# A change to a kernel

A Trainium2 kernel in Tile for eight cores. Each change is traced through the code before it is run; then its result is given, and at the end why.

## The inputs

From the reference program:

~~~python
kernel_name = 'mk_decoder_preln_d1_seqx_r2_029c3d'
~~~

The reference program's inputs, by name, type and shape, before any split over the cores:

~~~text
x: bfloat16 [4, 1024, 512]
ctx_1024: bfloat16 [4, 1024, 512]
L0_attn_Wqkv: bfloat16 [512, 1536]
L0_attn_bqkv: bfloat16 [1536]
L0_attn_Wout: bfloat16 [512, 512]
L0_attn_bout: bfloat16 [512]
L0_xattn_wq: bfloat16 [512, 512]
L0_xattn_bq: bfloat16 [512]
L0_xattn_wk: bfloat16 [512, 512]
L0_xattn_bk: bfloat16 [512]
L0_xattn_wv: bfloat16 [512, 512]
L0_xattn_bv: bfloat16 [512]
L0_xattn_wo: bfloat16 [512, 512]
L0_xattn_bo: bfloat16 [512]
L0_xattn_pos_bias: bfloat16 [1024, 1024]
L0_xattn_gamma: bfloat16 [512]
L0_xattn_beta: bfloat16 [512]
L0_xattn_w1: bfloat16 [512, 2048]
L0_xattn_b1: bfloat16 [2048]
L0_xattn_w2: bfloat16 [2048, 512]
L0_xattn_b2: bfloat16 [512]
L0_ffn_w1: bfloat16 [2048, 512]
L0_ffn_conv_w: bfloat16 [2048, 1, 3]
L0_ffn_conv_b: bfloat16 [2048]
L0_ffn_w2: bfloat16 [512, 2048]
~~~

## The kernel

This version passes the check below. Parts that the changes do not touch are left out, as marked.

~~~python
import math
import numpy as np
import concourse.tile as tile
from concourse import mybir, bass
from concourse.masks import make_identity
from concourse.libnrt import PhysicalAddress, get_dma_mask_from_physical, logical_to_physical_core_id
AF = mybir.ActivationFunctionType
ALU = mybir.AluOpType
AX = mybir.AxisListType
BF = mybir.dt.bfloat16
F16 = mybir.dt.float16
F32 = mybir.dt.float32
E = mybir.EngineType
G8 = [list(range(8))]
NH = 16
# ... lines 16 to 49 left out
def weave(chains, skew):
    n = max(len(c) for c in chains) + skew * (len(chains) - 1)
    for t in range(n):
        for a, c in enumerate(chains):
            i = t - skew * a
            if 0 <= i < len(c) and c[i] is not None:
                c[i]()
# ... lines 57 to 59 left out
def _body(tc, ins, outs):
# ... lines 61 to 63 left out
    pe, dve, act, pool, sp = nc.tensor, nc.vector, nc.scalar, nc.gpsimd, nc.sync
# ... lines 65 to 67 left out
    def mm(out, lhsT, rhs, start, stop, **kw):
        pe.matmul(out, lhsT=lhsT, rhs=rhs, start=start, stop=stop, skip_group_check=True, **kw)
    def p2p(cc, out, in_, sem, arm, rank):
        lg = arm.logical
        ph = logical_to_physical_core_id(lg - lg % 8 + rank, arm.node_id_4)
        tgt = PhysicalAddress.from_phys(ph, node_id=arm.node_id_4)
        cc.remote_dma(out, in_, remote_sem=sem, pid=tgt.pnc, routing_id=tgt.rid,
                      dma_engine_mask=get_dma_mask_from_physical(int(arm) % 128, ph))
    with ExitStack() as top:
        cp = top.enter_context(tc.sbuf_pool(name="const", bufs=1))
        rp0 = top.enter_context(tc.sbuf_pool(name="rp0", bufs=1, side="right"))
        midst = ExitStack()
        mp = midst.enter_context(tc.sbuf_pool(name="mid", bufs=1, side="right"))
# ... lines 81 to 84 left out
        psA = pa.enter_context(tc.psum_pool(name="psA", bufs=1))
# ... lines 86 to 110 left out
        sp.dma_start(out=w1n[:], in_=ins["L0_ffn_w1"].rearrange("(a p) d -> p a d", p=128))
        w2n = mp.tile([128, 4, 256], BF, name="w2n")
        sp.dma_start(out=w2n[:], in_=ins["L0_ffn_w2"].rearrange("(a p) d -> p a d", p=128))
# ... lines 114 to 119 left out
        for hp in range(2):
            load_al(hp)
        ctab = cp.tile([128, 162], F32, name="ctab")
        sp.dma_start(out=ctab[:].rearrange("p (o k) -> p o k", o=1), in_=core_d[:].rearrange("h p k -> p h k")[:, bass.ds(hf_sp, 1), :])
        for hp in range(2, 4):
            load_al(hp)
        wout = mp.tile([128, 4, 512], BF, name="wout")
        sp.dma_start(out=wout[:], in_=ins["L0_attn_Wout"].rearrange("(c p) n -> p c n", p=128))
        pw = mp.tile([128, 4, 3, 128], BF, name="pw")
        pbv = ins["L0_xattn_pos_bias"]
        sp.dma_start(out=pw[:, 0, 0, :], in_=pbv[0:128, 384:512])
        sp.dma_start(out=pw[:, 3, 2, :], in_=pbv[384:512, 512:640])
        for a in range(4):
            lo, hi = max(a - 1, 0), min(a + 1, 3)
            sp.dma_start(out=pw[:, a, lo - a + 1:hi - a + 2, :],
                         in_=pbv[128 * a:128 * a + 128, bass.ds(hf_sp * 512 + 128 * lo, 128 * (hi - lo + 1))])
        xw = {}
        for nm in ("wk", "wq", "wv"):
            xw[nm] = mp.tile([128, 4, 512], BF, name="x_" + nm)
            sp.dma_start(out=xw[nm][:], in_=ins["L0_xattn_" + nm].rearrange("(c p) n -> p c n", p=128))
        ctxt = mp.tile([128, 4, 512], BF, name="ctxt")
        sp.dma_start(out=ctxt[:], in_=ins["ctx_1024"][0].rearrange("(g p) d -> p g d", p=128))
        rows = cp.tile([1, 4, 512], BF, name="rows")
        for k, nm in enumerate(("L0_attn_bout", "L0_xattn_bo", "L0_xattn_b2", "L0_xattn_bv")):
            sp.dma_start(out=rows[:, k, :], in_=ins[nm].rearrange("(o n) -> o n", o=1))
        gb_b = cp.tile([128, 2, 512], BF, name="gb_b")
        for k, nm in enumerate(("gamma", "beta")):
            sp.dma_start(out=gb_b[:, k, :], in_=ins["L0_xattn_" + nm].rearrange("(o n) -> o n", o=1).broadcast_to([128, 512]))
        ones_row = cp.tile([1, 128], BF, name="ones_row")
        dve.memset(ones_row[:], 1.0)
        onesf = cp.tile([128, 128], F32, name="onesf")
        dve.memset(onesf[:], 1.0)
        vpo = ap_.tile([128, 4, NH, 33], BF, name="vpo")
        dve.memset(vpo[:, :, :, 32:33], 1.0)
        vpr = ap_.tile([128, 4, NH, 33], BF, name="vpr")
        vps = ap_.tile([128, 4, NH, 33], BF, name="vps")
        ident32 = cp.tile([128, 128], F32, name="ident32")
        pool.tensor_copy(ident32[:], ident[:])
        mk = mp.tile([128, 3, 128], BF, name="mk")
# ... lines 159 to 161 left out
        def ln_small(src, tag, nb=True):
            d = {}
            def s1():
                d["st"] = cp.tile([128, 6], F32, name="st", bufs=4)
                dve.bn_stats(d["st"][:], src())
            def s2():
                d["mv"] = cp.tile([128, 2], F32, name="mv", bufs=4)
                dve.bn_aggr(d["mv"][:], d["st"][:])
            def s3():
                d["ve"] = cp.tile([128, 1], F32, name="ve", bufs=4)
                dve.tensor_scalar(d["ve"][:], d["mv"][:, 1:2], EPS, None, ALU.add)
                d["rs"] = cp.tile([128, 1], F32, name="rs", bufs=4)
                pool.tensor_tensor(d["rs"][:], d["ve"][:], nhalf[:], ALU.pow)
            def s4():
                if nb:
                    d["nb"] = cp.tile([128, 1], F32, name="nb", bufs=4)
                    dve.scalar_tensor_tensor(d["nb"][:], d["mv"][:, 0:1], -1.0, d["rs"][:], ALU.mult, ALU.mult)
# ... lines 179 to 182 left out
        qT = ap_.tile([128, 4, 512], BF, name="qT")
        def ln1_chain(g):
            d, ch = ln_small(lambda: x_t[:, g, :], "a", nb=False)
            def norm():
                d["xn"] = stp.tile([128, 512], BF, name="xn", bufs=2)
                dve.tensor_scalar(d["xn"][:], x_t[:, g, :], d["mv"][:, 0:1], d["rs"][:], ALU.subtract, ALU.mult)
            def tp():
                pt = d["pt"] = psA.tile([128, 4, 128], BF, name="pt", tag="mm", bufs=2)
# ... lines 191 to 195 left out
        weave([ln1_chain(g) for g in range(4)], 2)
        vcol = cp.tile([128, 60], F32, name="vcol")
        pt = psA.tile([128, 60], BF, name="ptv", tag="mm", bufs=2)
# ... lines 199 to 202 left out
        bvb = cp.tile([128, 4], BF, name="bvb")
        dve.tensor_copy(bvb[:], vcol[:, 8:12])
        def proj(kind, j):
            d = {}
            def a(c0):
                def f():
                    if c0 == 0:
                        d["ps"] = psA.tile([128, 512], F32, name="ps", tag="mm", bufs=2)
                    for c in (c0, c0 + 1):
                        if kind == "v":
                            mm(d["ps"][:], xnT[:, c, 128 * j:128 * j + 128], wqkv[:, c, 1024:1536], c == 0, c == 3)
                        else:
                            o = 512 if kind == "k" else 0
                            mm(d["ps"][:], wqkv[:, c, o + 128 * j:o + 128 * j + 128], xnT[:, c, :], c == 0, c == 3)
                return f
            def e():
                if kind == "v":
                    dve.tensor_copy(vpo[:, j, :, 0:32], d["ps"][:].rearrange("p (h d) -> p h d", h=NH))
                else:
                    o, dst = (4, kTo) if kind == "k" else (0, qT)
                    if kind == "q" and j == 0:
                        act.activation(dst[:, j, :], d["ps"][:], AF.Identity, bias=bqk[:, o + j:o + j + 1])
                    else:
                        dve.tensor_scalar(dst[:, j, :], d["ps"][:], bqk[:, o + j:o + j + 1], None, ALU.add)
# ... lines 227 to 229 left out
        wsum = cp.tile([128, 2], F32, name="wsum")
# ... lines 231 to 233 left out
        wsg = cp.tile([128, 8, 2], F32, name="wsg")
        with tc.collective(replica_groups=G8, shared_outs=[wsg[:]], sems=1, stream="s0") as cc:
            inc = cc.remote_dma_broadcast_einops(wsg[:], wsum[:], remote_sem=cc.sems[0], repeat="R p f -> S p R f")
            cc.wait_inc(cc.sems[0], inc, acquire=[wsg[:]])
        from collections import defaultdict
        sched = defaultdict(list)
        def at(step, *fs):
            sched[step] += fs
        for g in range(4):
            at(g, *proj("v", g))
        for i, (kd, j) in enumerate((("k", 1), ("q", 1), ("k", 2), ("k", 3), ("q", 2), ("q", 3))):
            fs = proj(kd, j)
            st0 = (4, 6, 8, 10, 12, 24)[i]
            at(st0, fs[0])
            at(st0 + 1, fs[1], fs[2])
        def xch(part):
            def f():
                js = slice(2 * part, 2 * part + 2)
                outs_ = [kTr[:, js, :]] + ([vpr[:]] if part == 0 else [])
                with tc.collective(replica_groups=G8, shared_outs=outs_, sems=2, stream="kv%d" % part) as cc:
                    for arm in tc.SwitchCoreId([E.Pool]):
                        r = arm.logical % 8
                        p2p(cc, kTr[:, js, :], kTo[:, js, :], cc.sems[0], arm, r ^ 1)
                        if part == 0:
                            p2p(cc, vpr[:], vpo[:], cc.sems[1], arm, r ^ 1)
                    cc.wait_inc(cc.sems[0], 16, acquire=[kTr[:, js, :]])
# ... lines 260 to 273 stand in the diff
            dve.tensor_reduce(wst[:], wsg[:].rearrange("p r f -> p f r"), AX.X, ALU.add)
        def wq1():
            psw = psA.tile([128, 2], F32, name="psw", tag="mm", bufs=2)
            mm(psw[:], onesf[:], wst[:], True, True)
            dve.tensor_scalar(wmean[:], psw[:], 1.0 / (2048 * 512), 1e-5, ALU.mult, ALU.max)
            dve.reciprocal(winv[:], wmean[:])
        def wq2(k, part):
            def f():
                src = (w1n, w2n)[k][:].rearrange("p a b -> p (a b)")
                if part == 0:
                    wd[k] = mp.tile([128, 1024], F16, name="qt1", bufs=1)
                    dve.tensor_scalar(wd[k][:], src, winv[:, k:k + 1], 1536.0, ALU.mult, ALU.add)
                else:
                    dve.tensor_scalar(src, wd[k][:], 1536.0, -1.0, ALU.subtract, ALU.max)
                    dve.tensor_scalar(src, src, 1.0, None, ALU.min)
            return f
        def wtr(k):
            d = {}
            def a(i):
                def f():
                    if i == 0:
                        d["pt"] = psA.tile([128, 8, 128], BF, name="ptw", tag="mm", bufs=2)
                    for n in range(4 * i, 4 * i + 4):
                        src = w1n[:, n % 2, 128 * (n // 2):128 * (n // 2) + 128] if k == 0 else w2n[:, n % 4, 128 * (n // 4):128 * (n // 4) + 128]
                        pe.transpose(d["pt"][:, n, :], src, ident[:])
                return f
            def e():
                dst = w1s if k == 0 else w2s
                dve.tensor_copy(dst[:].rearrange("p a b -> p (a b)"), d["pt"][:].rearrange("p a b -> p (a b)"))
            return [a(0), a(1), e]
        def wbc():
            with tc.collective(replica_groups=G8, shared_outs=[w1q[:], w2q[:]], sems=1, stream="s1") as cc:
                i1 = cc.remote_dma_broadcast_einops(w1q[:], w1s[:], remote_sem=cc.sems[0], repeat="R p a f -> S p a R f")
                i2 = cc.remote_dma_broadcast_einops(w2q[:], w2s[:], remote_sem=cc.sems[0], repeat="R p a f -> S p R a f")
                cc.wait_inc(cc.sems[0], i1 + i2, acquire=[w1q[:], w2q[:]])
# ... lines 309 to 317 stand in the diff
        cc_t = cp.tile([128, 4], F32, name="cc_t")
        c8 = cp.tile([128, 4, 8], BF, name="c8")
        def ew1():
            for a in range(4):
                pool.tensor_tensor(pw[:, a, :, :], pw[:, a, :, :], mk[:], ALU.mult)
            pool.tensor_scalar(pw[:, 0, 0, :], pw[:, 0, 0, :], ctab[:, 0:1], None, ALU.mult)
            pool.tensor_scalar(pw[:, 3, 2, :], pw[:, 3, 2, :], ctab[:, 1:2], None, ALU.mult)
        def ew2_(a):
            def f():
                dve.tensor_reduce(wmx[:, a:a + 1], pw[:, a, :, :].rearrange("p n j -> p (n j)"), AX.X, ALU.max)
            return f
        def ew2b():
            dve.tensor_scalar(wmx[:], wmx[:], 0.0, -1.0, ALU.max, ALU.mult)
            act.activation(cc_t[:], wmx[:], AF.Exp)
        ew2 = [ew2_(0), ew2_(1), ew2_(2), ew2_(3), ew2b]
        def ew3(a):
            def f():
                act.activation(pw[:, a, :, :], pw[:, a, :, :], AF.Exp, bias=wmx[:, a:a + 1])
                if a == 0:
                    pool.tensor_scalar(pw[:, 0, 0, :], pw[:, 0, 0, :], ctab[:, 0:1], None, ALU.mult)
                if a == 3:
                    pool.tensor_scalar(pw[:, 3, 2, :], pw[:, 3, 2, :], ctab[:, 1:2], None, ALU.mult)
            return f
        def ew4(a):
            d = {}
            def f():
                d["pt"] = psA.tile([128, 3, 128], BF, name="pt3", tag="mm", bufs=2)
                for n in range(3):
                    pe.transpose(d["pt"][:, n, :], pw[:, a, n, :], ident[:])
            def e():
                v = ewT[:, a, 2, :]
                dst = bass.AP(v.tensor, v.offset, [v.ap[0], [256, 3], [1, 128]])
                dve.tensor_copy(dst, d["pt"][:])
            return [f, e]
        def ew5a():
            dve.tensor_tensor(c8[:], ctab[:, 2:34].rearrange("p (a b) -> p a b", a=4), cc_t[:].unsqueeze(2).broadcast_to([128, 4, 8]), ALU.mult)
        def ew5b():
            pt = psA.tile([8, 4, 128], BF, name="pt4", tag="mm", bufs=2)
# ... lines 356 to 358 left out
        ew5 = [ew5a, ew5b]
        rout = cp.tile([1, 512], BF, name="rout")
        convwf = cp.tile([128, 3, 16], F32, name="convwf")
        def misc1a():
            ps = wd["r"] = psA.tile([1, 512], F32, name="psr", tag="mm", bufs=2)
            for c in range(3):
                mm(ps[:], bvb[:, c:c + 1], wout[:, c, :], c == 0, False)
        def misc1b():
            ps = wd["r"]
# ... lines 368 to 370 left out
        misc1 = [misc1a, misc1b]
        dcv = cp.tile([128, 16, 3, 128], BF, name="dcv")
        def dcvf(i):
            def f():
                dve.tensor_scalar(dcv[:, i // 3, i % 3, :], ident[:], convwf[:, i % 3, i // 3:i // 3 + 1], None, ALU.mult)
            return f
        def misc2():
            pt = psA.tile([128, 3, 16], BF, name="ptc", tag="mm", bufs=2)
# ... lines 379 to 381 left out
        def al_rev(hp, g):
            v = al[hp][:, :, 128 * g:128 * g + 512]
            (p0, p1), (h0, h1), _ = v.ap
            return bass.AP(v.tensor, v.offset + 511, [[p0, p1], [h0, h1], [-1, 512]])
        ao = mp.tile([128, 4, 512], BF, name="ao")
        aoT = mp.tile([128, 4, 512], BF, name="aoT")
        isq = 1.0 / math.sqrt(32.0)
# ... lines 389 to 417 stand in the diff
        def aot(c):
            d = {}
            def f():
                d["pt"] = psA.tile([128, 4, 128], BF, name="pta", tag="mm", bufs=2)
                for a in range(4):
                    pe.transpose(d["pt"][:, a, :], ao[:, a, 128 * c:128 * c + 128], ident[:])
            def e():
                dve.tensor_copy(aoT[:, c, :], d["pt"][:].rearrange("p a t -> p (a t)"))
            return [f, e]
        def pv(i):
            hp, sd, g = steps[i]
            if g == 0:
                accs[hp, sd] = psA.tile([128, 4, 2, 33], F32, name="acc%d" % sd, bufs=1)
            acc, v = accs[hp, sd], (vpo, vps)[sd]
            for a in range(4):
                for r in range(2):
                    mm(acc[:, a, r, :], pms[i][:, r, 128 * a:128 * a + 128], v[:, g, 2 * hp + r, :], g == 0 and a == 0 and r == 0, g == 3)
            if g == 3:
                if sd == 0:
                    oss[hp] = ap_.tile([128, 4, 2, 33], F32, name="oS", bufs=5)
                    dve.tensor_copy(oss[hp][:], acc[:])
                else:
                    os_ = oss[hp]
                    tmp = ap_.tile([128, 4, 2, 33], F32, name="tmp", bufs=2)
                    dve.tensor_tensor(tmp[:], acc[:], fq[:, :, 2 * hp:2 * hp + 2].unsqueeze(3).broadcast_to([128, 4, 2, 33]), ALU.mult)
                    dve.tensor_tensor(os_[:], os_[:], tmp[:], ALU.add)
                    rc = ap_.tile([128, 4, 2], F32, name="rc", bufs=2)
                    dve.reciprocal(rc[:], os_[:, :, :, 32])
                    dve.tensor_tensor(ao[:, :, 64 * hp:64 * hp + 64].rearrange("p a (r d) -> p a r d", r=2), os_[:, :, :, 0:32],
# ... lines 447 to 453 stand in the diff
        for i, (hp, sd, g) in enumerate(steps):
            j, r0 = hp // 2, 2 * (hp % 2)
            kk = (kTo, kTr)[sd]
            sc = psA.tile([128, 2, 512], F32, name="sc", bufs=2)
            for r in range(2):
                rr = 32 * (r0 + r)
                mm(sc[:, r, :], kk[rr:rr + 32, j, 128 * g:128 * g + 128], qT[rr:rr + 32, j, :], True, True, tile_position=(rr, 0))
            pr = ap_.tile([128, 2, 512], BF, name="pr", bufs=5)
            act.activation(pr[:], sc[:], AF.Exp, scale=isq)
            for f in sched.pop(i, ()):
                f()
            if sd == 0:
                pm = ap_.tile([128, 2, 512], BF, name="pm", bufs=4)
                dve.tensor_tensor(pm[:], pr[:], al_rev(hp, g), ALU.mult)
                pms[i] = pm
                if g == 3 and hp + 4 < 8:
                    load_al(hp + 4)
# ... lines 471 to 482 left out
        def bank(shape=(128, 512), dt=F32):
            return psB.tile(list(shape), dt, name="mmb", tag="mm", bufs=8)
# ... lines 485 to 487 left out
        bp = af_s.enter_context(tc.sbuf_pool(name="aft", bufs=1, reuse_waits="tile"))
        x1 = late.tile([128, 4, 512], F32, name="x1")
        x2 = late.tile([128, 4, 512], F32, name="x2")
        xqT = late.tile([128, 4, 512], BF, name="xqT")
        w1 = wp.tile([128, 4, 2048], BF, name="w1")
        sp.dma_start(out=w1[:], in_=ins["L0_xattn_w1"].rearrange("(c p) n -> p c n", p=128))
        wo = wp.tile([128, 4, 512], BF, name="wo")
        sp.dma_start(out=wo[:], in_=ins["L0_xattn_wo"].rearrange("(c p) n -> p c n", p=128))
        embT = mp.tile([128, 4, 512], BF, name="embT")
        def op_chain(a):
# ... lines 498 to 500 left out
            def mpre():
                ps = d["ps"] = bank()
# ... lines 503 to 510 left out
            def norm():
                e["xn"] = bp.tile([128, 512], BF, name="xnb", bufs=2)
                act.activation(e["xn"][:], d["ps"][:], AF.Identity, bias=e["nb"][:], scale=e["rs"][:])
            def em():
                e["em"] = bp.tile([128, 512], BF, name="em", bufs=2)
                dve.tensor_tensor(e["em"][:], e["xn"][:], ctxt[:, a, :], ALU.add)
            def tp():
                e["pt"] = bank((128, 4, 128), BF)
                for c in range(4):
                    pe.transpose(e["pt"][:, c, :], e["em"][:, 128 * c:128 * c + 128], ident[:])
            def ev():
# ... lines 522 to 535 stand in the diff
        kmr = cp.tile([128, 4], F32, name="kmr")
        kps = [bank() for m in range(4)]
        for h in range(2):
            hs_ = slice(256 * h, 256 * h + 256)
            for m in range(4):
                for c in range(4):
                    mm(kps[m][:, hs_], xw["wk"][:, c, 128 * m:128 * m + 128], embT[:, c, hs_], h == 0 and c == 0, c == 3)
                if h == 1:
                    dve.tensor_reduce(kmx[:, m:m + 1], kps[m][:], AX.X, ALU.max)
        with tc.collective(replica_groups=G8, shared_outs=[kmr[:]], sems=1, stream="s2") as cc:
            for arm in tc.SwitchCoreId([E.Pool]):
                p2p(cc, kmr[:], kmx[:], cc.sems[0], arm, (arm.logical % 8) ^ 1)
            cc.wait_inc(cc.sems[0], 16, acquire=[kmr[:]])
        sg = bp.tile([128, 4, 512], BF, name="sg")
        bqh = cp.tile([128, 4], F32, name="bqh")
        dve.tensor_scalar(bqh[:], bqx, 0.5, None, ALU.mult)
        oneh = bp.tile([128, 4, 4], BF, name="oneh")
# ... lines 553 to 555 left out
        xe = bp.tile([128, 4, 2, 512], BF, name="xe")
        xh = bp.tile([128, 2, 2, 512], BF, name="xh")
        pool.memset(xh[:], 0.0)
        s8 = bp.tile([8, 2, 512], BF, name="s8")
        for m in range(4):
            ps = bank()
            for c in range(4):
                mm(ps[:], xw["wq"][:, c, 128 * m:128 * m + 128], embT[:, c, :], c == 0, c == 3)
            act.activation(sg[:, m, :], ps[:], AF.Tanh, bias=bqh[:, m:m + 1], scale=0.5)
            dve.tensor_scalar(sg[:, m, :], sg[:, m, :], 0.5, 0.5, ALU.mult, ALU.add)
        BO = (0, 3, 1, 2)
        pvs = {}
        for b in BO:
            ps = pvs[b] = bank()
# ... lines 570 to 572 left out
        km = cp.tile([128, 4], F32, name="km")
        dve.tensor_tensor(km[:], kmx[:], kmr[:], ALU.max)
        dve.tensor_scalar(km[:], km[:], -1.0, None, ALU.mult)
        ekT = bp.tile([128, 4, 512], BF, name="ekT")
        for m in range(4):
            act.activation(ekT[:, m, :], kps[m][:], AF.Exp, bias=km[:, m:m + 1])
        spb = None
        pte = {}
        for b in BO:
            pte[b] = bank((128, 4, 128), BF)
# ... lines 583 to 586 left out
            dve.tensor_tensor(xe[:, b, 0, :], xe[:, b, 1, :], pvs[b][:], ALU.mult)
        with tc.collective(replica_groups=G8, shared_outs=[xh[:]], sems=1, stream="s3") as cc:
            for arm in tc.SwitchCoreId([E.Pool]):
                r = arm.logical % 8
                if r % 2 == 0:
                    p2p(cc, xh[:, 0, :, :], xe[:, 3, :, :], cc.sems[0], arm, r ^ 1)
                else:
                    p2p(cc, xh[:, 1, :, :], xe[:, 0, :, :], cc.sems[0], arm, r ^ 1)
            cc.wait_inc(cc.sems[0], 16, acquire=[xh[:]])
        spb = [bank((4, 512)) for _ in range(2)]
# ... lines 597 to 601 left out
        with tc.collective(replica_groups=G8, shared_outs=[s8[4:8, :, :]], sems=1, stream="s3b") as cc:
            for arm in tc.SwitchCoreId([E.Pool]):
                r = arm.logical % 8
                p2p(cc, s8[4:8, :, :], s8[0:4, :, :], cc.sems[0], arm, r ^ 1)
            cc.wait_inc(cc.sems[0], 16, acquire=[s8[4:8, :, :]])
        for a in range(4):
            pool.tensor_tensor(x1[:, a, :], x1[:, a, :], gb_b[:, 1, :], ALU.add)
        nd = {}
        for k in (1, 0):
            for m in range(4):
                ps = nd[m, k] = bank()
                ms = slice(128 * m, 128 * m + 128)
                for b in range(4):
# ... lines 615 to 621 stand in the diff
                ms = slice(128 * m, 128 * m + 128)
                mm(ps[:, 0:128], xh[:, 0, k, ms], ewT[:, 0, 2, :], False, False)
                mm(ps[:, 384:512], xh[:, 1, k, ms], ewT[:, 5, 0, :], False, False)
# ... lines 625 to 639 stand in the diff
                pe.transpose(pt[:, c, 128 * (a % 2):128 * (a % 2) + 128], src[:, 128 * c:128 * c + 128], ident[:])
        hp_ = {}
        def wo_chain(a):
            ts = slice(128 * a, 128 * a + 128)
            d = {}
            e, ch = ln_small(lambda: d["ps"][:], "c")
            def m0():
                ps = d["ps"] = bank()
                for c in range(4):
                    mm(ps[:], yT[:, c, ts], wo[:, c, :], c == 0, False)
                mm(ps[:], ones_row[:], rows[:, 1, :], False, False)
                for c in range(4):
                    mm(ps[:, 128 * c:128 * c + 128], embT[:, c, ts], ident[:], False, c == 3)
            def norm():
                e["zn"] = wp.tile([128, 512], BF, name="zn", bufs=4)
                act.activation(e["zn"][:], d["ps"][:], AF.Identity, bias=e["nb"][:], scale=e["rs"][:])
            def tp():
                if a % 2 == 0:
                    hp_[a // 2] = bank((128, 4, 256), BF)
                half_t(e["zn"], hp_[a // 2], a)
            def ev():
                if a % 2 == 1:
                    pt = hp_[a // 2]
                    for c in range(4):
                        dst = aT[:, c, 256 * (a // 2):256 * (a // 2) + 256]
                        if c % 2 == 0:
                            dve.tensor_scalar(dst, pt[:, c, :], gam_c[:, c:c + 1], bet_c[:, c:c + 1], ALU.mult, ALU.add)
# ... lines 667 to 673 stand in the diff
        fp1 = ff_s.enter_context(tc.sbuf_pool(name="ff1", bufs=1, reuse_waits="tile"))
        w2 = fp1.tile([128, 16, 512], BF, name="w2")
        sp.dma_start(out=w2[:], in_=ins["L0_xattn_w2"].rearrange("(c p) n -> p c n", p=128))
        h1T = fp1.tile([128, 16, 512], BF, name="h1T")
        for h in range(2):
            hs_ = slice(256 * h, 256 * h + 256)
            for m2 in range(8):
                ps = bank()
                for k in range(2):
                    m = 2 * m2 + k
# ... lines 684 to 689 stand in the diff
        s1536 = cp.tile([128, 1], F32, name="s1536")
        dve.memset(s1536[:], 1536.0)
        def sm1(nm, n=1):
            return cp.tile([128, n], F32, name=nm, bufs=4)
        def f1_chain(a):
            ts = slice(128 * a, 128 * a + 128)
            d = {}
            e, ch = ln_small(lambda: d["ps"][:], "d")
            e2, ch2 = ln_small(lambda: x2[:, a, :], "e", nb=False)
            def m0():
                ps = d["ps"] = bank()
# ... lines 701 to 705 left out
            def norm():
                d["t1"] = fp1.tile([128, 512], BF, name="t1d", bufs=2)
                act.activation(d["t1"][:], d["ps"][:], AF.Identity, bias=e["nb"][:], scale=e["rs"][:])
            def gm():
                d["t2"] = fp1.tile([128, 512], BF, name="t2d", bufs=2)
                dve.tensor_tensor(d["t2"][:], d["t1"][:], gb_b[:, 0, :], ALU.mult)
            def ad():
                dve.tensor_tensor(x2[:, a, :], d["t2"][:], x1[:, a, :], ALU.add)
            def mxn():
                d["mx"] = sm1("mx", 2)
                dve.tensor_reduce(d["mx"][:, 0:1], x2[:, a, :], AX.X, ALU.max)
                dve.tensor_reduce(d["mx"][:, 1:2], x2[:, a, :], AX.X, ALU.min)
            def amx():
                t = d["dd"] = sm1("dd", 2)
                dve.tensor_scalar(t[:], d["mx"][:], e2["mv"][:, 0:1], None, ALU.subtract)
                d["am"] = sm1("am")
                dve.scalar_tensor_tensor(d["am"][:], t[:, 1:2], -1.0, t[:, 0:1], ALU.mult, ALU.max)
            def scl():
                d["iv"] = sm1("iv")
                t = sm1("ivt")
                dve.tensor_scalar(t[:], d["am"][:], e2["rs"][:], 1e-5, ALU.mult, ALU.max)
                dve.tensor_scalar(d["iv"][:], t[:], 1.0 / 127.0, None, ALU.mult)
                r = sm1("ivr")
                dve.reciprocal(r[:], d["iv"][:])
                d["s"] = sm1("sq")
                dve.tensor_tensor(d["s"][:], r[:], e2["rs"][:], ALU.mult)
                m = sm1("smn")
                dve.tensor_tensor(m[:], e2["mv"][:, 0:1], d["s"][:], ALU.mult)
                d["b"] = sm1("sb")
                dve.tensor_scalar(d["b"][:], m[:], -1.0, 1536.0, ALU.mult, ALU.add)
            def q1():
                d["q16"] = fp1.tile([128, 512], F16, name="q16", bufs=2)
                act.activation(d["q16"][:], x2[:, a, :], AF.Identity, bias=d["b"][:], scale=d["s"][:])
            def q2():
                d["xq"] = fp1.tile([128, 512], BF, name="xq", bufs=2)
                dve.tensor_scalar(d["xq"][:], d["q16"][:], 1536.0, d["iv"][:], ALU.subtract, ALU.mult)
            def tp():
                if a % 2 == 0:
                    hpq[a // 2] = bank((128, 4, 256), BF)
                half_t(d["xq"], hpq[a // 2], a)
            def ev():
                if a % 2 == 1:
                    act.copy(xqT[:, :, 256 * (a // 2):256 * (a // 2) + 256], hpq[a // 2][:])
# ... lines 749 to 756 stand in the diff
        fp0 = fq_s.enter_context(tc.sbuf_pool(name="ffnh", bufs=1, reuse_waits="tile", side="right"))
        hs = fp0.tile([128, 16, 514], BF, name="hs")
        def hmm(h, m0, m1):
            hs_ = slice(256 * h, 256 * h + 256)
            for m2 in range(m0, m1):
                ps = bank()
                for k in range(2):
                    m = 2 * m2 + k
                    for c in range(4):
                        mm(ps[:, 256 * k:256 * k + 256], w1q_l(c, m), xqT[:, c, hs_], k == 0 and c == 0, c == 3)
                dst = hs[:, 2 * m2:2 * m2 + 2, 1 + 256 * h:257 + 256 * h]
                src = ps[:].rearrange("p (k t) -> p k t", k=2)
                if m2 % 2:
                    dve.tensor_scalar(dst, src, wmean[:, 0:1], None, ALU.mult)
                else:
                    act.activation(dst, src, AF.Copy, scale=wmean[:, 0:1])
        hmm(0, 0, 5)
        for a in (2, 3):
            for f in chs[a][1]:
# ... lines 776 to 782 left out
        with tc.collective(replica_groups=G8, shared_outs=[halr[:]], sems=1, stream="s4") as cc:
            for arm in tc.SwitchCoreId([E.Pool]):
                r = arm.logical % 8
                if r % 2 == 0:
                    p2p(cc, halr[:, 0, :], edge[:, 1, :], cc.sems[0], arm, r ^ 1)
                else:
                    p2p(cc, halr[:, 1, :], edge[:, 0, :], cc.sems[0], arm, r ^ 1)
            cc.wait_inc(cc.sems[0], 16, acquire=[halr[:]])
# ... lines 791 to 793 left out
        fp = top.enter_context(tc.sbuf_pool(name="ffn", bufs=1, reuse_waits="tile"))
        hal = fp0.tile([128, 4, 2], BF, name="hal")
        outf = outs[0].rearrange("b s d -> (b s) d").rearrange("(r a p) d -> p r a d", r=8, p=128)
        slT = fp.tile([128, 16, 512], BF, name="slT")
        D = {}
        def halo():
            dve.tensor_copy(hal[:], halr[:].rearrange("p s c -> p c s"))
            psh = bank((128, 16, 2))
# ... lines 802 to 804 left out
            dve.tensor_scalar(hs[:, :, 0], psh[:, :, 0], wmean[:, 0:1], None, ALU.mult)
            dve.tensor_scalar(hs[:, :, 513], psh[:, :, 1], wmean[:, 0:1], None, ALU.mult)
        def conv(h):
            d = D[h] = {}
            hs_ = slice(256 * h, 256 * h + 256)
            st = []
            def mmf(m2):
                def f():
                    ps = bank((128, 2, 256))
                    for k in range(2):
                        m = 2 * m2 + k
                        for t in range(3):
                            mm(ps[:, k, :], dcv[:, m, t, :], hs[:, m, 256 * h + t:256 * h + t + 256], k == 0 and t == 0, t == 2)
                    for k in range(2):
                        m = 2 * m2 + k
                        act.activation(slT[:, m, hs_], ps[:, k, :], AF.Silu, bias=convb_c[:, m:m + 1])
                return f
            def red(i):
                def f():
                    mx = fp.tile([128, 256], BF, name="mx", bufs=3)
                    dve.tensor_reduce(mx[:], slT[:, 4 * i:4 * i + 4, hs_].rearrange("p m t -> p t m"), AX.X, ALU.max, apply_absolute_value=True)
                    if i:
                        mn = fp.tile([128, 256], BF, name="mn", bufs=2)
                        dve.tensor_tensor(mn[:], d["mx"][:], mx[:], ALU.max)
                        mx = mn
                    d["mx"] = mx
                return f
            for m2 in range(8):
                st.append(mmf(m2))
# ... lines 834 to 840 stand in the diff
                pe.transpose(pt[:, n, :], d["mx"][:, 128 * n:128 * n + 128], ident[:])
            am = sm1("amf", 2)
            dve.tensor_reduce(am[:], pt[:], AX.X, ALU.max)
            iv = sm1("ivf", 2)
# ... lines 845 to 911 stand in the diff
~~~

## The check

Each version is built for the chip and then run in the instruction-level simulator with its race detector on. The run must end, and the outputs must be finite and agree with the reference within bounds. A version can fail by a data race, a semaphore race, a deadlock, NaN or inf, wrong values, a read of memory that it has not written, or a refusal by the build. The simulator fills memory that was never written with NaN and refuses most reads of bytes that still belong to an earlier tile. Tile gives a tile its slot at its first write; tiles of one tag take their slots in the order in which the code first writes them, while other ready work may be reordered; a deadlock over slots is found when the kernel is built.

## Change 1, to the kernel above

~~~diff
--- before.py
+++ after.py
@@ -260,14 +260,26 @@
                     if part == 0:
                         cc.wait_inc(cc.sems[1], 16, acquire=[vpr[:]])
             return f
-        at(6, xch(0))
+        at(6, xch(0), lambda: [vsc(g) for g in range(4)])
         at(12, xch(1))
         wmean = cp.tile([128, 2], F32, name="wmean")
         winv = cp.tile([128, 2], F32, name="winv")
         w1s = mp.tile([128, 4, 256], BF, name="w1s")
-        w2s = mp.tile([128, 2, 512], BF, name="w2s")
+        w2s = mp.tile([128, 2, 512], F16, name="w2s")
         w1q = rp0.tile([128, 4, 8, 256], BF, name="w1q")
-        w2q = cp.tile([128, 8, 2, 512], BF, name="w2q")
+        w2q = cp.tile([128, 8, 2, 512], F16, name="w2q")
+        noff = cp.tile([128, 128], F16, name="noff")
+        pool.memset(noff[:], -1536.0)
+        corr = cp.tile([128, 512], F32, name="corr")
+        def corrf(i):
+            def f():
+                if i == 0:
+                    wd["c"] = psA.tile([128, 512], F32, name="psc", tag="mm", bufs=2)
+                if i < 16:
+                    mm(wd["c"][:], noff[:], w2q[:, i // 2, i % 2, :], i == 0, i == 15)
+                else:
+                    dve.tensor_copy(corr[:], wd["c"][:])
+            return f
         wst = cp.tile([128, 2], F32, name="wst")
         wd = {}
         def wq0():
@@ -309,9 +321,7 @@
         gk = ctab[:, 98:162].rearrange("p (a h) -> p a h", a=4)
         fq = ctab[:, 34:98].rearrange("p (a h) -> p a h", a=4)
         def vsc(g):
-            def f():
-                dve.tensor_tensor(vps[:, g, :, :], vpr[:, g, :, :], gk[:, g, :].unsqueeze(2).broadcast_to([128, NH, 33]), ALU.mult)
-            return f
+            pool.tensor_tensor(vps[:, g, :, :], vpr[:, g, :, :], gk[:, g, :].unsqueeze(2).broadcast_to([128, NH, 33]), ALU.mult)
         ewT = cp.tile([128, 6, 3, 128], BF, name="ewT")
         cf8 = cp.tile([8, 512], BF, name="cf8")
         wmx = cp.tile([128, 4], F32, name="wmx")
@@ -389,29 +399,27 @@
         at(0, ew1)
         at(9, wq0)
         at(11, wq1)
-        for i in range(4):
-            at(14 + i, vsc(i))
         for i, (k, p_) in enumerate(((0, 0), (0, 1), (1, 0), (1, 1))):
-            at(18 + i, wq2(k, p_))
+            at((16, 17, 18, 24)[i], wq2(k, p_))
         for k in range(2):
             fs = wtr(k)
             for i in range(3):
-                at(24 + 3 * k + i, fs[i])
-        at(30, wbc)
+                at((21, 22, 24, 28, 29, 32)[3 * k + i], fs[i])
+        at(33, wbc)
         for i in range(5):
-            at(22 + i, ew2[i])
+            at((25, 26, 32, 33, 34)[i], ew2[i])
         for a in range(4):
-            at(29 + 2 * a, ew3(a))
+            at(36 + 2 * a, ew3(a))
             fs = ew4(a)
-            at(34 + 2 * a, fs[0])
-            at(35 + 2 * a, fs[1])
-        at(36, ew5[0])
-        at(43, ew5[1])
-        at(44, misc1[0])
-        at(45, misc1[1])
-        at(47, misc2)
-        for i in range(48):
-            at(49 + i // 4, dcvf(i))
+            at(41 + 2 * a, fs[0])
+            at(42 + 2 * a, fs[1])
+        at(43, ew5[0])
+        at(49, ew5[1])
+        at(12, misc2)
+        at(44, misc1[0], misc1[1])
+        for i in range(16):
+            at(46 + i, corrf(i))
+        at(62, corrf(16))
         units = [(0, 0), (1, 0), (2, 0), (3, 0), (0, 1), (4, 0), (1, 1), (5, 0), (2, 1), (6, 0), (3, 1), (7, 0), (4, 1), (5, 1), (6, 1), (7, 1)]
         steps = [(hp, sd, g) for hp, sd in units for g in range(4)]
         accs, oss, pms = {}, {}, {}
@@ -447,7 +455,7 @@
                                       rc[:].unsqueeze(3).broadcast_to([128, 4, 2, 32]), ALU.mult)
                     if hp % 2 == 1:
                         fs = aot(hp // 2)
-                        st0 = min(i + 8, 62) if hp < 7 else 99
+                        st0 = min(i + 7, 62) if hp < 7 else 99
                         at(st0, fs[0])
                         at(st0 + 1, fs[1])
         LAG = 3
@@ -522,14 +530,13 @@
                 act.copy(embT[:, :, ts], e["pt"][:])
             return mpre, [m0, lambda: (cpx(), ch[0]()), ch[1], ch[2], ch[3], norm, em, tp, ev]
         opc = [op_chain(a) for a in range(4)]
-        for a in range(2):
-            opc[a][0]()
+        opc[0][0]()
         pt3 = bank((128, 4, 128), BF)
         for a in range(4):
             pe.transpose(pt3[:, a, :], ao[:, a, 384:512], ident[:])
         for h in range(2):
             (act.copy, dve.tensor_copy)[h](aoT[:, 3, 256 * h:256 * h + 256], pt3[:, 2 * h:2 * h + 2, :].rearrange("p a t -> p (a t)"))
-        for a in range(2, 4):
+        for a in range(1, 4):
             opc[a][0]()
         weave([c[1] for c in opc], 1)
         kmx = cp.tile([128, 4], F32, name="kmx")
@@ -615,7 +622,7 @@
                     lo, hi = max(0, b - 1), min(3, b + 1)
                     mm(ps[:, 128 * lo:128 * hi + 128], xe[:, b, k, ms], ewT[:, b + 1, lo - b + 1:hi - b + 2, :].rearrange("p n t -> p (n t)"), b == 0, False)
         yT = bp.tile([128, 4, 512], BF, name="yT")
-        rds = {}
+        rds, tns = {}, {}
         for k in (1, 0):
             for m in range(4):
                 ps = nd[m, k]
@@ -625,15 +632,13 @@
                 mm(ps[:], s8[:, k, ms], cf8[:], False, True)
                 if k == 1:
                     rds[m] = bp.tile([128, 512], F32, name="rd%d" % m)
-                    if m == 0:
-                        dve.reciprocal(rds[m][:], ps[:])
-                    else:
-                        act.activation(rds[m][:], ps[:], AF.Ln)
-        for m in (1, 2, 3):
+                    act.activation(rds[m][:], ps[:], AF.Ln)
+                else:
+                    tns[m] = bp.tile([128, 512], BF, name="tn%d" % m)
+                    dve.tensor_tensor(tns[m][:], ps[:], sg[:, m, :], ALU.mult)
+        for m in range(4):
             act.activation(rds[m][:], rds[m][:], AF.Exp, scale=-1.0)
-        for m in range(4):
-            dve.tensor_tensor(rds[m][:], rds[m][:], sg[:, m, :], ALU.mult)
-            dve.tensor_tensor(yT[:, m, :], rds[m][:], nd[m, 0][:], ALU.mult)
+            dve.tensor_tensor(yT[:, m, :], tns[m][:], rds[m][:], ALU.mult)
         aT = wp.tile([128, 4, 512], BF, name="aT")
         def half_t(src, pt, a):
             for c in range(4):
@@ -667,7 +672,7 @@
                         else:
                             act.activation(dst, pt[:, c, :], AF.Identity, bias=bet_c[:, c:c + 1], scale=gam_c[:, c:c + 1])
             return [m0, ch[0], ch[1], ch[2], ch[3], norm, tp, ev]
-        weave([wo_chain(a) for a in range(4)], 2)
+        weave([wo_chain(a) for a in range(4)], 3)
         af_s.close()
         midst.close()
         ff_s = ExitStack()
@@ -684,6 +689,8 @@
                     for c in range(4):
                         mm(ps[:, 256 * k:256 * k + 256], w1[:, c, 128 * m:128 * m + 128], aT[:, c, hs_], k == 0 and c == 0, c == 3)
                 m = 2 * m2
+                for k in range(3):
+                    dcvf(24 * h + 3 * m2 + k)()
                 act.activation(h1T[:, m, hs_], ps[:, 0:256], AF.Relu, bias=b1_c[:, m:m + 1])
                 dve.tensor_scalar(h1T[:, m + 1, hs_], ps[:, 256:512], b1_c[:, m + 1:m + 2], 0.0, ALU.add, ALU.max)
         hpq = {}
@@ -749,8 +756,10 @@
             c1 = [m0, ch[0], ch[1], ch[2], ch[3], norm, gm, ad, lambda: (ch2[0](), mxn()), lambda: (ch2[1](), ch2[2]()), amx, scl, q1, q2]
             return c1, [tp, ev]
         chs = [f1_chain(a) for a in range(4)]
-        full = [chs[0][0] + chs[0][1], chs[1][0] + chs[1][1], chs[2][0], chs[3][0]]
-        weave(full, 4)
+        weave([c[0] for c in chs], 8)
+        for a in (0, 1):
+            for f in chs[a][1]:
+                f()
         def w1q_l(c, m):
             return w1q[:, c, m // 2, 128 * (m % 2):128 * (m % 2) + 128]
         fq_s = ExitStack()
@@ -834,7 +843,7 @@
                 if m2 % 2:
                     st.append(red(m2 // 2))
             return st
-        def scale(h):
+        def scale1(h):
             d = D[h]
             pt = bank((128, 2, 128), BF)
             for n in range(2):
@@ -845,67 +854,89 @@
             dve.tensor_scalar(iv[:], am[:], 1e-5, 1.0 / 127.0, ALU.max, ALU.mult)
             sc1 = sm1("scf", 2)
             dve.reciprocal(sc1[:], iv[:])
-            dg = fp.tile([128, 2, 128], F32, name="dg", bufs=2)
+            dg = d["dg"] = fp.tile([128, 2, 128], F32, name="dg", bufs=2)
             for n in range(2):
                 dve.tensor_scalar(dg[:, n, :], ident32[:], sc1[:, n:n + 1], None, ALU.mult)
             osc = d["osc"] = sm1("osc", 2)
             dve.tensor_scalar(osc[:], iv[:], wmean[:, 1:2], None, ALU.mult)
+        def scale2(h):
+            d = D[h]
             pb_ = bank((128, 256))
-            mm(pb_[:], onesf[:], dg[:].rearrange("p n t -> p (n t)"), True, True)
+            mm(pb_[:], onesf[:], d["dg"][:].rearrange("p n t -> p (n t)"), True, True)
             sB = d["sB"] = fp.tile([128, 256], F32, name="sB", bufs=2)
             act.copy(sB[:], pb_[:])
-            d["q"] = fp.tile([128, 16, 256], BF, name="qT", bufs=2)
-        MAG = 12582912.0
+            d["q"] = fp.tile([128, 16, 256], F16, name="qT", bufs=2)
         def quant(h, m2):
             d = D[h]
             t = fp.tile([128, 2, 256], F32, name="qt", bufs=4)
             eng = pool if m2 in (3, 6) else dve
             eng.tensor_tensor(t[:], slT[:, 2 * m2:2 * m2 + 2, 256 * h:256 * h + 256], d["sB"][:].unsqueeze(1).broadcast_to([128, 2, 256]), ALU.mult)
-            def e():
-                dve.tensor_scalar(d["q"][:, 2 * m2:2 * m2 + 2, :], t[:], MAG, MAG, ALU.add, ALU.subtract)
-            return e
+            act.activation(d["q"][:, 2 * m2:2 * m2 + 2, :], t[:], AF.Identity, bias=s1536[:])
+        def out_mm(h, n):
+            d = D[h]
+            ps = d["o", n] = bank()
+            for m in range(16):
+                mm(ps[:], d["q"][:, m, 128 * n:128 * n + 128], w2q[:, m // 2, m % 2, :], m == 0, m == 15)
         def out_(h, n):
             d = D[h]
             a = 2 * h + n
-            ps = bank()
-            for m in range(16):
-                mm(ps[:], d["q"][:, m, 128 * n:128 * n + 128], w2q[:, m // 2, m % 2, :], m == 0, m == 15)
+            o1 = fp.tile([128, 512], F32, name="o1", bufs=2)
+            dve.tensor_tensor(o1[:], d["o", n][:], corr[:], ALU.add)
             ot = fp.tile([128, 512], BF, name="ot", bufs=4)
-            dve.scalar_tensor_tensor(ot[:], ps[:], d["osc"][:, n:n + 1], x2[:, a, :], ALU.mult, ALU.add)
-            og = fp.tile([128, 8, 512], BF, name="og", bufs=2)
-            with tc.collective(replica_groups=G8, shared_outs=[og[:]], sems=1, stream="o%d" % a) as cc:
-                inc = cc.remote_dma_broadcast_einops(og[:], ot[:], remote_sem=cc.sems[0], repeat="R p f -> S p R f")
-                cc.wait_inc(cc.sems[0], inc, acquire=[og[:]])
-            sp.dma_start(out=outf[:, :, a, :], in_=og[:])
-        def quants(h, ms, dl):
-            for m2 in ms:
-                dl.append(quant(h, m2))
-                if len(dl) > 2:
-                    dl.pop(0)()
+            dve.scalar_tensor_tensor(ot[:], o1[:], d["osc"][:, n:n + 1], x2[:, a, :], ALU.mult, ALU.add)
+            for arm in tc.SwitchCoreId([E.Pool, E.SP]):
+                r = arm.logical % 8
+                if r == 0:
+                    lg = arm.logical
+                    me = int(arm) % 128
+                    n_in = sum(bin(get_dma_mask_from_physical(logical_to_physical_core_id(lg + q, arm.node_id_4), me)).count("1") for q in range(1, 8))
+                    sp.dma_start(out=outf[:, 0, a, :], in_=ot[:])
+                    if a == 0:
+                        cc_o.wait_entry_barrier(synchronizes=[])
+                    cc_o.wait_inc(cc_o.sems[a], n_in, acquire=[og[:, a, :, :]])
+                    sp.dma_start(out=outf[:, 1:8, a, :], in_=og[:, a, 1:8, :])
+                else:
+                    p2p(cc_o, og[:, a, r, :], ot[:], cc_o.sems[a], arm, 0)
         halo()
         for f in conv(0):
             f()
-        c1 = conv(1)
-        for f in c1[:6]:
-            f()
-        scale(0)
-        dl = []
-        quants(0, range(0, 3), dl)
-        for f in c1[6:9]:
-            f()
-        quants(0, range(3, 6), dl)
-        for f in c1[9:]:
-            f()
-        quants(0, range(6, 8), dl)
-        for f in dl:
-            f()
-        scale(1)
-        out_(0, 0)
-        dl = []
-        quants(1, range(8), dl)
-        for f in dl:
-            f()
-        out_(0, 1)
-        out_(1, 0)
-        out_(1, 1)
+        og = fp.tile([128, 4, 8, 512], BF, name="og")
+        with tc.collective(replica_groups=G8, shared_outs=[og[:]], sems=4, stream="o") as cc_o:
+            c1 = conv(1)
+            c1[0]()
+            c1[1]()
+            scale1(0)
+            c1[2]()
+            c1[3]()
+            c1[4]()
+            scale2(0)
+            quant(0, 0)
+            c1[5]()
+            quant(0, 1)
+            c1[6]()
+            quant(0, 2)
+            c1[7]()
+            quant(0, 3)
+            c1[8]()
+            c1[9]()
+            quant(0, 4)
+            c1[10]()
+            c1[11]()
+            for m2 in range(5, 8):
+                quant(0, m2)
+            out_mm(0, 0)
+            scale1(1)
+            out_mm(0, 1)
+            scale2(1)
+            quant(1, 0)
+            quant(1, 1)
+            quant(1, 2)
+            out_(0, 0)
+            for m2 in range(3, 8):
+                quant(1, m2)
+            out_(0, 1)
+            out_mm(1, 0)
+            out_(1, 0)
+            out_mm(1, 1)
+            out_(1, 1)
         fq_s.close()
~~~

### Trace

**1. Diff in order.**
- `xch(0)` gains a lambda calling four `vsc` multiplies, now on Pool. `w2s` and `w2q` become F16. New: `noff`, `corr`, `corrf`, and a PSUM tile `psc` of tag "mm".
- Steps of wq2, wtr, wbc, ew2 to ew5, misc1 and misc2 move. `dcvf` moves out of the attention steps.
- `aot` uses `i + 7`. `pt3` comes before `opc[1][0]`.
- Every denominator uses Ln/Exp. New `tns` (4 × 1 KiB). The wo weave has skew 3.
- `dcvf` is emitted in the ffn loop. The f1 weave has skew 8, with the first `[tp, ev]` pairs after it.
- `scale` is split, q becomes F16 with offset 1536, and `corr` is added in `out_`.
- Four output broadcasts become one collective of four semaphores, gathered on rank 0.

**2. vsc.** The lambda runs at step 6, after the function body has bound `vsc`, `gk` and `vps`. In the list it follows `xch(0)`, whose `cc.wait_inc(cc.sems[1], 16, acquire=[vpr[:]])` covers the read. All three operands are SBUF, so Pool may take them. The first use of `vps` is unit 4, steps 16 to 19, and `pv` lags by 3. The write is emitted ten steps before that.

**3. Quantised w2.** `wq2` runs at 16, 17, 18, 24. `qt1` has one slot: wd[0] is last read at 17 and wd[1] is written at 18. w1n is final at 17 and transposed at 21 and 22; w2n is final at 24 and transposed at 28 and 29. Copies to w1s and w2s are at 24 and 32, and `wbc` is at 33. Source and destination of the w2 broadcast are both F16, and -1, 0, 1 are exact. `corrf(0)` reads `w2q` at 46, after the acquire.

**4. Does psc starve tag "mm"?** It holds one of two slots from 46 to 62. Other tiles:
- step 46: ew4(2)'s evacuation is listed before `corrf(0)`
- 47/48: ew4(3)
- 49: ew5b
- aot for i = 43 at 50/51
- aot for i = 55 at 62/63, listed after `corrf(16)`, which was registered earlier

Besides psc, one tile is open at a time, and slots come from a free pool. Earlier steps: at 24, `ptw` and the q3 `ps` make two, and the first closes there. At 12, q2's `ps` plus misc2's tile make two. At 11, k3's `ps` and `psw` make two. At 34/35, aot is alone. At 44, ew4(1) evacuates before misc1. PSUM totals 2 + 2 accumulators + 4 for `sc` = 8 banks. No cycle appears.

**5. ew chain.** Reduces run at 25, 26, 32, 33 and ew2b at 34. ew3 runs at 36, 38, 40, 42 and ew4 at 41, 43, 45, 47. ew5a at 43 reads `cc_t` from 34. Each reader follows its writer. misc2's source lines are left out, so whether its input exists by step 12 is not shown.

**6. dcv.** `24 * h + 3 * m2 + k` gives 0 for (0,0,0), 23 for (0,7,2), 24 for (1,0,0) and 47 for (1,7,2). All 48 blocks are written once, before `conv(0)`.

**7. Attention tail.** `nd` holds eight banks as before. k = 1 tiles are read by Ln and k = 0 tiles by the `tns` multiply, a DVE instruction with one PSUM input. Each `rds[m]` gets its Exp before the final product. One bf16 rounding is added, which is small. The wo weave still has `zn` for four chains.

**8. f1 weave: is `xq` short of slots?** `xq` has bufs=2, and q2 of chains 0 to 3 is emitted at t = 13, 21, 29, 37, while `tp` for chain 0 is emitted after all of them. xq(2) must wait for the release of xq(0), whose reader is a later-emitted PE transpose. Does that transpose need anything behind xq(2)? It needs xq(0) and a "mmb" bank after the four `m0` banks. m0(2) and m0(3) read h1T and w2, not xq, and eight banks exist. The transpose, on PE, becomes ready while q2(2), on DVE, is not. The `q16` slots free through q2(0) and q2(1). The helper tags have bufs=4 and at most two chains overlap. The dependency graph has no cycle.

**9. Output arithmetic.** F16 spacing in 1024 to 2048 is 1, so 1536 + q with |q| ≤ 127 rounds to an integer. The matmul gives 1536·Σw + Σq·w, and `corr` gives -1536·Σw over the same 16 blocks and 128 rows. 1536 · 2048 = 3,145,728, plus at most 260,096, stays under 2^24, so fp32 is exact. Both matmul operands are F16. `s1536` is written before `quant` runs.

**10. Conv interleave.** `conv` returns 8 mmf + 4 red = 12 entries, and c1[0] to c1[11] each run once. `scale1(0)` reads D[0]["mx"], an `mn` tile. `D[1]` is a separate dict, so nothing overwrites that name. `dg` is set in scale1 and read in scale2. quant(0, 0..7) precedes out_mm(0, 0), and quant(1, 0..7) precedes out_mm(1, 0). Banks "o" 0 and 1 wait for `out_` with six others free.

**11. Gather.** Ranks 1 to 7 write `og[:, a, r, :]`, disjoint in r and a. Rank 0 reads slots 1:8 after `acquire=[og[:, a, :, :]]` and stores slot 0 from `ot`, so the unwritten og slot 0 is never read. Each a has its own semaphore, so increments cannot mix. Does `n_in` match? It sums mask bits for q = 1..7 with source first and `me` second, the order the sender's `get_dma_mask_from_physical(int(arm) % 128, ph)` uses. The pair exchanges wait for 16, which fits a 16-bit mask at one increment per engine. The Trainium skill says each participating engine posts a +1 for ordinary DMAs; the helper's masks for remote pairs are not shown. Rank 0's arm sends nothing, and for a = 0 it calls `wait_entry_barrier`. Senders do not wait for later results from rank 0, so no cross-core cycle exists.

**12. Who writes the output?** Formerly every core stored all eight slices; now only rank 0 does. Rank 0 covers r = 0 and 1:8 for each a in 0..3, all rows. Whether the other cores' output copies are compared is not printed.

**13. Space.** og grows from 16 to 32 KiB, o1 adds 4 KiB, and corr with noff adds 2.25 KiB. The printed ffn tiles sum to roughly 90 KiB, after the mid and aft pools have closed. The full total cannot be formed.

**14. Weighing.** No printed line gives a definite fault. The riskiest new access is rank 0's read of `og`, closed by `cc_o.wait_inc(cc_o.sems[a], n_in, ...)`. Remaining doubts are the increment count, rank-0-only output and the `xq` slots. The forecast is a pass.

Verdict before the run: it passes the check (chance of passing: 72 in 100).

### Result

The version passed the check.

## Why change 1 passed

A near version deadlocked:

~~~text
concourse.bass_interp.DeadlockException: Deadlock detected!
Tile pta_2798 (needed by I-2799, InstMatmult from kernel.py::432) is waiting for a slot of tag 'mm' of pool 'psA' (bufs=2); all of that tag's slots are held by psc_2714, psr_2793.
If the tiles on a line above must be live at the same time, raise bufs= for their tag or give some of them another tag.
Core 0, ins I-2800, InstMatmult from kernel.py::432 deadlocked waiting for instruction I-2799, InstMatmult from kernel.py::432 to start in instruction I-2800
Core 0, ins I-2801, InstMatmult from kernel.py::432 deadlocked waiting for instruction I-2800, InstMatmult from kernel.py::432 to start in instruction I-2801
[cut]
~~~

From that version to this one:

~~~diff
--- before.py
+++ after.py
@@ -417,6 +417,5 @@
         at(49, ew5[1])
         at(12, misc2)
-        at(50, misc1[0])
-        at(51, misc1[1])
+        at(44, misc1[0], misc1[1])
         for i in range(16):
             at(46 + i, corrf(i))
~~~

The change could most easily have broken on the two "mm" slots of `psA`. `psc` opens at step 46 in `corrf(0)` and is copied out only at 62 by `corrf(16)`, so one slot serves everything between. `at(44, misc1[0], misc1[1])` keeps this right: both halves of misc1 run together, after the evacuation of ew4(1) and before `psc` exists. Inside the window ew4(3), ew5b and aot then take the free slot one after another.

The near version had `at(50, misc1[0])` and `at(51, misc1[1])`. For `pv(43)`, `min(i + 7, 62)` is 50, and aot is appended during the loop, behind misc1[0]. Step 50 therefore opened `psr`, then asked for `pta`, while the half that finishes `psr` came at 51. The message names exactly this: `pta_2798` waits, with `psc_2714` and `psr_2793` holding both slots. misc1b's body is not printed. Likely its remaining work on `psr`, a group opened with stop False, stood behind `pta` in the code's order.

The rule comes from the check's text and the message: tiles of one tag are first written in code order, and a slot frees only after its tile's last use; that deadlocks where all of the tag's slots are held and, for every holding tile, the work that would finish it stands behind the waiting write and cannot be reordered ahead of it.

The trace in hindsight. The forecast was right. Step 4 decided it: one other "mm" tile open beside `psc`, and "At 44, ew4(1) evacuates before misc1".

One detail there is false: "At 11, k3's `ps` and `psw` make two". `at(st0 + 1, fs[1], fs[2])` is registered before `at(11, wq1)`, so k3's evacuation precedes `psw` and only one tile is open. The two-slot limit holds either way.

Step 4 relied on the unprinted end of misc1b, and step 5 on misc2's unprinted lines. Step 11 left the remote masks open and step 12 the rank-0-only store. The simulator pass settles these doubts for the check, along with the `xq` slots of step 8 and the space total of step 13. It settles nothing about timing on a chip.

To carry over. When a PSUM accumulator is held across many scheduled steps in a two-slot tag, list every other tile of that tag in the window, in registration order within each step, including those appended while the loop runs. Check that each is finished before the next one's first write.
